# A change to a kernel

A Trainium2 kernel in raw Bass. Each change is traced through the code before it is run; then its result is given, and at the end why.

## The inputs

From the reference program:

~~~python
kernel_name = 'mk_xattn_seq_d2_seqx_r8_ae09c7'
~~~

The reference program's inputs, by name, type and shape:

~~~text
x: float32 [32, 56, 128]
ctx_1024: float32 [32, 1500, 128]
mask_BxS_bf0: bool [32, 56]
L0_xattn_sa_wqkv: float32 [128, 384]
L0_xattn_sa_wproj: float32 [128, 128]
L0_xattn_sa_bproj: float32 [128]
L0_xattn_ed_wkv: float32 [128, 256]
L0_xattn_ed_wq: float32 [128, 128]
L0_xattn_ed_wproj: float32 [128, 128]
L0_xattn_ed_bproj: float32 [128]
L0_xattn_ff_w1: float32 [128, 512]
L0_xattn_ff_b1: float32 [512]
L0_xattn_ff_w2: float32 [512, 128]
L0_xattn_ff_b2: float32 [128]
L0_xattn_ln1_g: float32 [128]
L0_xattn_ln1_b: float32 [128]
L0_xattn_ln2_g: float32 [128]
L0_xattn_ln2_b: float32 [128]
L0_xattn_ln3_g: float32 [128]
L0_xattn_ln3_b: float32 [128]
L1_xattn_Wq: float32 [128, 128]
L1_xattn_bq: float32 [128]
L1_xattn_Wk: float32 [128, 128]
L1_xattn_bk: float32 [128]
L1_xattn_Wv: float32 [128, 128]
L1_xattn_bv: float32 [128]
L1_xattn_Wo: float32 [128, 128]
L1_xattn_bo: float32 [128]
L1_xattn_ln_g: float32 [128]
L1_xattn_ln_b: float32 [128]
~~~

## The kernel

This version passes the check below. Parts that the changes do not touch are left out, as marked.

~~~python
from contextlib import ExitStack, contextmanager
import concourse.bass as bass
from concourse import mybir
from concourse.alu_op_type import AluOpType as ALU
F32 = mybir.dt.float32
F32R = mybir.dt.float32r
U8 = mybir.dt.uint8
ACT = mybir.ActivationFunctionType
AX = mybir.AxisListType
B, T, J, C, H = 32, 56, 1500, 128, 16
D = C // H
FF = 4 * C
GH = 4
G = H // GH
HT = H * T
GT = GH * T
NT = 12
JP = J // NT
JB = J // 3
SM = HT // 128
KROWS = 96 + SM
VH = D + 1
VW = 168
TOK = B * T
PT = 2 * T
NP = B // 2
NU = 8
UT = TOK // NU
UP = UT // PT
UB = B // NU
EPS = 1e-5
MASKED = -1e30
def build(nc, x, ctx, mask, w, out):
    with ExitStack() as stack:
        def sb(name, shape, dt=F32):
            return stack.enter_context(nc.sbuf_tensor(name, shape, dt))
        s = {
            "ident": sb("ident", [128, 128]),
            "head_mask": sb("head_mask", [128, H]),
            "quad_mask": sb("quad_mask", [128, GH]),
            "minus_half": sb("minus_half", [128, NT]),
            "zero_cols": sb("zero_cols", [128, 1]),
            "rows": sb("rows", [PT, 6, C]),
            "cols": sb("cols", [C, 9]),
            "bq_scaled": sb("bq_scaled", [C, 1]),
# ... lines 46 to 52 stand in the diff
        s["wq1"] = sb("wq1", [C, C])
        for layer in (0, 1):
            s[f"wk{layer}"] = sb(f"wk{layer}", [C, C])
            s[f"wv{layer}"] = sb(f"wv{layer}", [C, C])
            s[f"wo{layer}"] = sb(f"wo{layer}", [C, C])
        ps = stack.enter_context(nc.psum_tensor("ps", [128, 8, 512], F32))
        with ExitStack() as own:
            for name, shape in (("wqkv", [C, 3 * C]), ("wproj", [C, C]), ("wproj_heads", [C, GH, C]), ("w1", [C, FF]), ("w2", [C, 4, C]),
                                ("ed_wkv", [C, 2 * C]), ("b1_cols", [C, 4]), ("causal", [128, T]),
                                ("causal_low", [128, T]), ("wq0", [C, C]), ("x_all", [PT, NP, C])):
                s[name] = own.enter_context(nc.sbuf_tensor(name, shape, F32))
            s["pad"] = own.enter_context(nc.sbuf_tensor("pad", [128, NP, T], U8))
            setup(nc, s, own, ps, x, mask, w)
            with ExitStack() as inner:
                inputs = {name: inner.enter_context(nc.sbuf_tensor(name, shape, F32)) for name, shape in (
                    ("a_qT", [C, TOK]), ("a_kT", [C, B, T]), ("a_v", [T, B, C]), ("a_x_b", [PT, NP, C]))}
                with ExitStack() as own:
                    projections_and_ff(nc, s, own, ps, inputs)
                with ExitStack() as own:
                    self_attention(nc, s, own, ps, inputs)
        for layer in (0, 1):
            with ExitStack() as own:
                cross_attention(nc, s, own, ps, ctx, layer)
            with ExitStack() as own:
                after_cross(nc, s, own, ps, layer, out)
@contextmanager
def semaphores(nc, prefix, names):
    m = {n: nc.alloc_semaphore(prefix + n) for n in names}
    yield m
    nc.clear_and_free_semaphores(list(m.values()))
    nc.all_engine_barrier()
def wait_alone(eng, gates, sem, value):
    eng.wait_ge(sem, value)
    eng.sem_inc(gates, 1)
COLS = ["L0_xattn_ln1_g", "L0_xattn_ln1_b", "L0_xattn_ln2_g", "L0_xattn_ln2_b", "L0_xattn_ln3_g",
        "L0_xattn_ln3_b", "L1_xattn_bq", "L1_xattn_bk", "L1_xattn_bv"]
LN1_G, LN1_B, LN2_G, LN2_B, LN3_G, LN3_B, BQ, BK, BV = range(9)
ROWS = ["L0_xattn_sa_bproj", "L0_xattn_ed_bproj", "L0_xattn_ff_b2", "L1_xattn_bo", "L1_xattn_ln_g",
        "L1_xattn_ln_b"]
SA_B, ED_B, FF_B2, BO, LN_G, LN_B = range(6)
SCALE = [C ** -0.5, D ** -0.5]
def setup(nc, s, own, ps, x, mask, w):
    m = own.enter_context(semaphores(nc, "su_", ["loaded", "pad_zeroed", "mask_loaded", "consts", "consts_dve", "bias_ready", "folded"]))
    loaded, consts, consts_dve = m["loaded"], m["consts"], m["consts_dve"]
    bias_ready, folded = m["bias_ready"], m["folded"]
    loads = [
        (s["x_all"][:, :, :], x.rearrange("b t d -> (b t) d").rearrange("(n p) d -> p n d", p=PT)),
        (s["wqkv"][:, :], w["L0_xattn_sa_wqkv"]),
        (s["wproj"][:, :], w["L0_xattn_sa_wproj"]),
        (s["w1"][:, :], w["L0_xattn_ff_w1"]),
        (s["w2"][:, :, :], w["L0_xattn_ff_w2"].rearrange("(k p) n -> p k n", p=C)),
        (s["ed_wkv"][:, :], w["L0_xattn_ed_wkv"]),
        (s["wq0"][:, :], w["L0_xattn_ed_wq"]),
        (s["wo0"][:, :], w["L0_xattn_ed_wproj"]),
        (s["wq1"][:, :], w["L1_xattn_Wq"]),
        (s["wk1"][:, :], w["L1_xattn_Wk"]),
        (s["wv1"][:, :], w["L1_xattn_Wv"]),
        (s["wo1"][:, :], w["L1_xattn_Wo"]),
        (s["b1_cols"][:, :], w["L0_xattn_ff_b1"].rearrange("(k p) -> p k", p=C)),
    ]
    loads += [(s["cols"][:, i:i + 1], w[n].unsqueeze(1)) for i, n in enumerate(COLS)]
    loads += [(s["rows"][:, i, :], w[n].unsqueeze(0).to_broadcast([PT, C])) for i, n in enumerate(ROWS)]
    with nc.Block() as block:
        @block.sync
        def _(sp):
            with nc.allow_non_contiguous_dma("parameters as columns, once"):
                for dst, src in loads[::2]:
                    sp.dma_start(dst, src).then_inc(loaded, 16)
                sp.wait_ge(m["pad_zeroed"], 1)
                for u in range(2):
                    sp.dma_start(s["pad"][64 * u:64 * u + T, :, :],
                                 mask.rearrange("(n u) s -> u n s", u=2)[u:u + 1, :, :].to_broadcast([T, NP, T])
                                 ).then_inc(m["mask_loaded"], 16)
                sp.wait_ge(m["mask_loaded"], 32)
        @block.scalar
        def _(act):
            with nc.allow_non_contiguous_dma("parameters as columns, once"):
                for dst, src in loads[1::2]:
                    act.dma_start(dst, src).then_inc(loaded, 16)
        @block.gpsimd
# ... lines 133 to 164 left out
        def _(dve):
# ... lines 166 to 176 left out
            nc.vector.tensor_tensor(s["rows"][:, FF_B2, :], s["rows"][:, FF_B2, :], s["rows"][:, ED_B, :],
# ... lines 178 to 189 left out
class Counts:
# ... lines 191 to 196 left out
    def part(self, name, item, k):
# ... lines 198 to 204 left out
def projections_and_ff(nc, s, own, ps, inputs):
# ... lines 206 to 211 left out
    per = {"stat": UP, "aggr": UP, "ve_done": 1, "rstd_done": 1, "xhat_done": UP, "transposed": 1, "h1": 1,
           "h3": 1, "k_proj": 1, "q_proj": 1, "v_proj": 1, "kT": 1, "qT": 1, "v": 1, "hidden": 2, "relu": 4,
           "ff_proj": 1, "ff": 1, "gates": 1, "x_b": 1}
    m = Counts(own.enter_context(semaphores(nc, "f_", list(per))), per)
    m.give_credit(nc)
    def statistics(dve, n, u):
        dve.wait_ge(*m.done("xhat_done", n - 2))
        for p in range(UP):
            nc.vector.bn_stats(stats[u][:, p, :],
                               x_all[:, bass.ds(n * UP + p, 1), :].rearrange("p a n -> p (a n)")
                               ).then_inc(m["stat"], 1)
        wait_alone(dve, m["gates"], *m.done("stat", n))
# ... lines 224 to 227 left out
    def normalise(dve, n, u):
        dve.wait_ge(*m.done("rstd_done", n))
        dve.wait_ge(*m.done("transposed", n - 2))
        for p in range(UP):
            nc.vector.tensor_scalar(xhat[u][:, p, :], x_all[:, bass.ds(n * UP + p, 1), :].rearrange("p a n -> p (a n)"),
# ... lines 233 to 239 left out
    def read_keys(dve, n):
        dve.wait_ge(*m.done("k_proj", n))
        nc.vector.tensor_copy(inputs["a_kT"][:, bass.ds(n * UB, UB), :],
                              ps[:, 1, 0:UT].rearrange("p (b t) -> p b t", t=T)).then_inc(m["kT"], 1)
    def read_values(dve, n):
        dve.wait_ge(*m.done("v_proj", n))
        nc.vector.tensor_copy(inputs["a_v"][:, bass.ds(n * UB, UB), :],
                              ps[0:T, 3, :].rearrange("p (b n) -> p b n", n=C)).then_inc(m["v"], 1)
    def read_ff(dve, n):
        dve.wait_ge(*m.done("ff_proj", n))
        nc.vector.tensor_tensor(s["resid"][:, bass.ds(n * UP, UP), :],
                                ps[0:PT, 6, 0:UP * C].rearrange("p (a n) -> p a n", n=C),
                                s["rows"][:, FF_B2, :].unsqueeze(1).to_broadcast([PT, UP, C]), ALU.add
# ... lines 253 to 258 left out
    def add_projection_bias(pool, n):
        nc.gpsimd.tensor_tensor(x_b[:, bass.ds(n * UP, UP), :], x_all[:, bass.ds(n * UP, UP), :],
                                s["rows"][:, SA_B, :].unsqueeze(1).to_broadcast([PT, UP, C]), ALU.add
# ... lines 262 to 267 left out
    def read_queries(act, n):
        act.wait_ge(*m.done("q_proj", n))
        nc.scalar.activation(inputs["a_qT"][:, bass.ds(n * UT, UT)], ps[:, 2, 0:UT], ACT.Copy, scale=SCALE[0]
                             ).then_inc(m["qT"], 1)
    def relu(act, n, u):
        act.wait_ge(*m.done("ff_proj", n - 2))
        for k in range(4):
            if k % 2 == 0:
                act.wait_ge(*m.part("hidden", n, k // 2 + 1))
# ... lines 277 to 292 left out
    def project_values(pe, n, u):
        wait_alone(pe, m["gates"], *m.done("v", n - 1))
# ... lines 295 to 298 left out
    def project_hidden(pe, n, u):
        pe.wait_ge(*m.done("h3", n))
        for k in range(4):
            if k % 2 == 0:
                pe.wait_ge(*m.part("relu", n - 1, k + 2))
# ... lines 304 to 361 left out
def run_steps(eng, step, first, looped, end, count):
    for i in range(first, looped[0]):
# ... lines 364 to 369 left out
def self_attention(nc, s, own, ps, inputs):
# ... lines 371 to 383 left out
    per = {"k_blocked": 2, "q_staged": 1, "v_staged": 1, "scored": 1, "masked": 2, "maximum": 1, "shifted": 1,
# ... lines 385 to 387 left out
           "q_hi_done": 1, "q_lo_done": 1, "resid_done": 1, "gates": 1, "pe_gates": 1, "prepared": 1}
    m = Counts(own.enter_context(semaphores(nc, "a_", list(per))), per)
    m.give_credit(nc)
    def block_keys(pool, j, u):
        pool.wait_ge(*m.done("scored", j - 2))
        for w in range(2):
            nc.gpsimd.tensor_tensor(kblk[u][:, w, :, :],
                                    kT[:, bass.ds(2 * j + w, 1), :].to_broadcast([C, H, T]),
# ... lines 396 to 402 left out
    def extend_residual(pool, j, u):
        pool.wait_ge(*m.done("r1_done", j))
        nc.gpsimd.tensor_tensor(s["resid"][:, bass.ds(j, 1), :], s["resid"][:, bass.ds(j, 1), :],
# ... lines 406 to 411 left out
    def low_queries(pool, j, u):
        pool.wait_ge(*m.done("q_hi_done", j))
        nc.gpsimd.tensor_tensor(s["q_lo"][:, bass.ds(j * PT, PT)], q32[u][:, :],
                                s["q_hi"][:, bass.ds(j * PT, PT)].bitcast(F32), ALU.subtract
# ... lines 416 to 427 left out
    def mask_and_shift(dve, j, u):
        dve.wait_ge(*m.done("scored", j))
        dve.wait_ge(*m.done("exped", j - 2))
        for half in range(2):
            hs = slice(8 * half, 8 * half + 8)
            nc.vector.tensor_tensor(scores[u][:, hs, :], ps[:, 4 + half, 0:8 * T].rearrange("p (h t) -> p h t", t=T),
                                    bias[:, bass.ds(j, 1), :].to_broadcast([128, 8, T]), ALU.add
# ... lines 435 to 442 left out
    def residual_and_statistics(dve, j, u):
# ... lines 444 to 446 left out
        nc.vector.tensor_tensor(r1[u][:, :].unsqueeze(1), ps[0:PT, 7, 0:C].unsqueeze(1),
                                x_b[:, bass.ds(j, 1), :], ALU.add).then_inc(m["r1_done"], 1)
        dve.wait_ge(*m.done("r1_done", j))
        nc.vector.bn_stats(stats[u][:, :], r1[u][:, :]).then_inc(m["stat"], 1)
        wait_alone(dve, m["gates"], *m.done("stat", j))
# ... lines 452 to 454 left out
    def stage_queries(act, j, u):
        act.wait_ge(*m.done("scored", j - 2))
        nc.scalar.activation(q_pair[u][:, :, 0:T], qT[:, bass.ds(j * PT, PT)].rearrange("p (w t) -> p w t", t=T),
                             ACT.Copy).then_inc(m["q_staged"], 1)
    def stage_values(act, j, u):
        act.wait_ge(*m.done("weighed", j - 2))
        nc.scalar.activation(v_pair[u][:, :, :], v_all[:, bass.ds(2 * j, 2), :], ACT.Copy
# ... lines 462 to 465 left out
    def read_probabilities(act, j, u):
        act.wait_ge(*m.done("weighed", j - 2))
        for k in range(TJ):
            act.wait_ge(*m.part("p_turned", j, k + 1))
# ... lines 470 to 482 left out
    def high_queries(act, j, u):
# ... lines 484 to 487 left out
        nc.scalar.activation(s["q_hi"][:, bass.ds(j * PT, PT)], q32[u][:, :], ACT.Copy).then_inc(m["q_hi_done"], 1)
# ... lines 489 to 498 left out
    def turn_probabilities(pe, j, u):
        pe.wait_ge(*m.done("divided", j))
        for k in range(TJ):
            wait_alone(pe, m["pe_gates"], *(m.part("p_read", j, k - 1) if k >= 2 else
                                            m.part("p_read", j - 1, k + TJ - 1)))
# ... lines 504 to 518 left out
    def weigh_values(pe, j, u):
# ... lines 520 to 522 left out
        for w in range(2):
            for g in range(G):
# ... lines 525 to 532 left out
                         ).then_inc(m["q_projected"], 1)
    def gpsimd_step(pool, p, u, has):
        if has(1):
            divide(pool, p + 1, 1 - u)
        if has(3):
            block_keys(pool, p + 3, 1 - u)
        if has(-1):
            extend_residual(pool, p - 1, 1 - u)
            reciprocal_deviation(pool, p - 1, 1 - u)
        if has(-2):
            low_queries(pool, p - 2, u)
    def vector_step(dve, p, u, has):
        if has(-2):
            normalise(dve, p - 2, u)
        if has(1):
            denominators(dve, p + 1, 1 - u)
        if has(-1):
            residual_and_statistics(dve, p - 1, 1 - u)
        if has(2):
            mask_and_shift(dve, p + 2, u)
    def scalar_step(act, p, u, has):
        if has(-1):
            read_weighed(act, p - 1, 1 - u)
        if has(3):
            stage_queries(act, p + 3, 1 - u)
        if has(0):
            read_probabilities(act, p, u)
        if has(1):
            exponential(act, p + 1, 1 - u)
        if has(-2):
            gain(act, p - 2, u)
            high_queries(act, p - 2, u)
        if has(2):
            stage_values(act, p + 2, u)
    def tensor_step(pe, p, u, has):
        if has(0):
            turn_probabilities(pe, p, u)
        if has(-1):
            project_out(pe, p - 1, 1 - u)
        if has(-2):
            transpose_xhat(pe, p - 2, u)
        if has(2):
            score(pe, p + 2, u)
        if has(-2):
            project_queries(pe, p - 2, u)
        if has(0):
            weigh_values(pe, p, u)
    with nc.Block() as block:
        @block.vector
        def _(dve):
            for u in range(2):
                nc.vector.memset(q_pair[u][:, :, :], 0.0).then_inc(m["prepared"], 1)
            nc.vector.scalar_tensor_tensor(out=bias[:, :, :], in0=s["pad"][:, :, :], scalar=MASKED,
                                           in1=s["causal"][:, :].unsqueeze(1).to_broadcast([128, NP, T]),
                                           op0=ALU.mult, op1=ALU.add).then_inc(m["prepared"], 1)
    with nc.Block() as block:
        @block.vector
        def _(dve):
            run_steps(dve, vector_step, -3, (2, NP - 4), NP + 2, NP)
        @block.gpsimd
        def _(pool):
            run_steps(pool, gpsimd_step, -3, (2, NP - 4), NP + 2, NP)
        @block.scalar
        def _(act):
            run_steps(act, scalar_step, -3, (2, NP - 4), NP + 2, NP)
        @block.tensor
        def _(pe):
            run_steps(pe, tensor_step, -3, (2, NP - 4), NP + 2, NP)
def cross_attention(nc, s, own, ps, ctx, layer):
    def sb(name, shape, dt=F32):
        return own.enter_context(nc.sbuf_tensor(f"c{layer}_{name}", shape, dt))
    raw = [sb(f"raw{u}", [JP, NT, C]) for u in range(2)]
    xhat = [sb(f"xhat{u}", [JP, NT, C]) for u in range(2)] if layer == 0 else raw
    stats = sb("stats", [JP, NT, 6])
    mv = sb("mv", [JP, NT, 2])
    ve = sb("ve", [JP, NT])
    rstd = sb("rstd", [JP, NT])
    ctxT = sb("ctxT", [C, J])
    k_hi = sb("k_hi", [C, J], F32R)
    k_lo = sb("k_lo", [C, J], F32R)
# ... lines 613 to 618 stand in the diff
    probs = [sb(f"probs{u}", [JP, HT]) for u in range(2)]
    wk, wv = s[f"wk{layer}"], s[f"wv{layer}"]
    k_bias = s["kv_bias"][:, 0:1] if layer == 0 else s["cols"][:, BK:BK + 1]
    CREDIT = {"scored": 1, "exped": 2, "summed": 2, "sums_read": 1, "transposed": 2, "v_read": 1,
              "copied": 16, "max_scored": 1, "normed": 1, "stats_read": 0}
# ... lines 624 to 635 stand in the diff
    AHEAD = 3 if layer == 0 else 2
    def load(sp, q, u):
        sp.dma_start(raw[u][:, :, :].rearrange("p n d -> p (n d)").unsqueeze(1),
                     ctx_rows[:, bass.ds(q, 1), :]).then_inc(m[f"loaded{u}"], 16)
    def load_ahead(sp, b, u):
        if layer == 0:
            sp.wait_ge(m["normed"], b + 2 + CREDIT["normed"])
        else:
            sp.wait_ge(m["transposed"], 3 * (b + 1) + CREDIT["transposed"])
        load(sp, b + AHEAD, (u + AHEAD) % 2)
    def copy_keys(sp, q, u, first):
        sp.wait_ge(m["k_hi_done"], 3 * (q + 1))
        sp.wait_ge(m["k_lo_done"], 3 * (q + 1))
        if not first:
            sp.wait_ge(m["scored"], 12 * (q - 1) + CREDIT["scored"])
        for part, src in enumerate((k_hi, k_lo, k_hi)):
# ... lines 652 to 663 stand in the diff
        qT = s["q_hi"][:, bass.ds(q * T, T)].bitcast(F32)
        nc.gpsimd.tensor_tensor(q_blk[u][:, :, :], qT.unsqueeze(1).to_broadcast([C, H, T]),
                                s["head_mask"][:, :].unsqueeze(2).to_broadcast([C, H, T]), ALU.mult
                                ).then_inc(m["q_blk_done"], 1)
# ... lines 668 to 677 stand in the diff
    def ones_of_values(pool, u):
        nc.gpsimd.memset(v_op[u][:, :, :], 1.0).then_inc(m["value_ones"], 1)
    def reciprocal_deviation(pool, q):
        pool.wait_ge(m["ve_done"], q + 1)
        nc.gpsimd.tensor_tensor(rstd[:, :], ve[:, :], s["minus_half"][0:JP, :], ALU.pow
                                ).then_inc(m["rstd_done"], 1)
    def normalise_first(dve):
        dve.wait_ge(m["rstd_done"], 1)
        for n in range(NT):
            xh = nc.vector.tensor_scalar(xhat[0][:, n, :], raw[0][:, n, :], mv[:, n, 0:1], rstd[:, n:n + 1],
                                         ALU.subtract, ALU.mult)
        xh.then_inc(m["normed"], 1)
    def normalise(pool, q, u, first):
        reciprocal_deviation(pool, q)
        if not first:
            pool.wait_ge(m["transposed"], 3 * (q - 1) + CREDIT["transposed"])
        nc.gpsimd.tensor_tensor(xhat[u][:, :, :], raw[u][:, :, :],
                                mv[:, :, 0:1].to_broadcast([JP, NT, C]), ALU.subtract
                                ).then_inc(m["centred"], 1)
        pool.wait_ge(m["centred"], q)
        pool.wait_ge(m["rstd_done"], q + 1)
        nc.gpsimd.tensor_tensor(xhat[u][:, :, :], xhat[u][:, :, :],
                                rstd[:, :].unsqueeze(2).to_broadcast([JP, NT, C]), ALU.mult
                                ).then_inc(m["normed"], 1)
    def row_statistics(dve, q, u, tiles):
        if tiles[0] == 0:
            dve.wait_ge(*loaded(q, u))
        for n in tiles:
            nc.vector.bn_stats(stats[:, n, :], raw[u][:, n, :]).then_inc(m["stat"], 1)
    def variances(dve, q, first):
        if not first:
            dve.wait_ge(m["normed"], q + CREDIT["normed"])
        wait_alone(dve, m["gates"], m["stat"], NT * (q + 1))
        for n in range(NT):
            nc.vector.bn_aggr(mv[:, n, :], stats[:, n, :]).then_inc(m["aggr"], 1)
        dve.wait_ge(m["aggr"], NT * (q + 1))
        nc.vector.tensor_scalar(ve[:, :], mv[:, :, 1], EPS, None, ALU.add).then_inc(m["ve_done"], 1)
    def read_ctxT(dve, q, a):
        dve.wait_ge(m["transposed"], 3 * q + a + 1 + CREDIT["transposed"])
        nc.vector.tensor_copy(ctxT[:, JB * a:JB * a + JB], ps[:, 4 + a, 0:JB]).then_inc(m["ctxT_done"], 1)
    def low_keys(dve, q, a, first):
        if a == 0 and not first:
            dve.wait_ge(m["copied"], CPY * q + CREDIT["copied"])
        dve.wait_ge(m["k_hi_done"], 3 * q + a + 1)
        nc.vector.scalar_tensor_tensor(out=k_lo[:, JB * a:JB * a + JB], in0=ps[:, 4 + a, 0:JB],
                                       scalar=k_bias, in1=k_hi[:, JB * a:JB * a + JB].bitcast(F32),
                                       op0=ALU.add, op1=ALU.subtract).then_inc(m["k_lo_done"], 1)
    def maximum(dve, q, i, first):
        dve.wait_ge(m["max_scored"], 3 * SM * q + i + 1 + CREDIT["max_scored"])
        if i == 0 and not first:
            dve.wait_ge(m["negmax_done"], q)
        nc.vector.tensor_reduce(part_max[:, i // 3, i % 3:i % 3 + 1], ps[:, 4 + i % 3, 0:JB], AX.X, ALU.max
                                ).then_inc(m["max_done"], 1)
    def join_maxima(dve, q, first):
        dve.wait_ge(m["max_done"], 3 * SM * (q + 1))
        if not first:
            dve.wait_ge(m["max_turned"], q)
        nc.vector.tensor_reduce(negmax[:, :], part_max[:, :, :], AX.X, ALU.max, negate=True
                                ).then_inc(m["negmax_done"], 1)
    def maxima_rows(dve, q, u):
        dve.wait_ge(m["max_turned"], q + 1)
        nc.vector.tensor_tensor(q_op[u][96:KROWS, :, :, :].rearrange("p g h t -> p (g h t)").rearrange(
                                    "p (a n) -> p a n", n=128),
# ... lines 741 to 747 stand in the diff
    def exponential(act, b, u, n):
        act.wait_ge(m["scored"], NT * b + n + 1 + CREDIT["scored"])
        act.wait_ge(m["summed"], NT * b + n - 1 + CREDIT["summed"])
        k = n % 2
        nc.scalar.activation(probs[k][:, :].rearrange("p (a n) -> p a n", a=2),
                             ps[0:JP, 2 * k:2 * k + 2, 0:2 * GT], ACT.Exp).then_inc(m["exped"], 1)
    def high_keys(act, q, a, first):
        act.wait_ge(m["k_projected"], 3 * q + a + 1)
        if a == 0 and not first:
            act.wait_ge(m["copied"], CPY * q + CREDIT["copied"])
        nc.scalar.activation(k_hi[:, JB * a:JB * a + JB], ps[:, 4 + a, 0:JB], ACT.Identity, bias=k_bias
                             ).then_inc(m["k_hi_done"], 1)
    def ones_of_keys(act, u):
        nc.scalar.activation(k_op[u][96:KROWS, :, :], s["minus_half"][96:KROWS, 0:1].unsqueeze(2).to_broadcast(
                                 [SM, G, J]), ACT.Copy, scale=-2.0).then_inc(m["key_ones"], 1)
    def read_values(act, q, u, a, bank):
        act.wait_ge(m["v_projected"], 3 * q + a + 1)
        nc.scalar.activation(v_op[u][:, 4 * a:4 * a + 4, 0:H * VH].rearrange(
                                 "p n (h e) -> p n h e", e=VH)[:, :, :, 0:D],
                             ps[0:JP, bank, :].rearrange("p (b h d) -> p b h d", b=4, d=D), ACT.Copy
                             ).then_inc(m["v_read"], 1)
    def transpose_ctx(pe, q, u, first):
        pe.wait_ge(*source_ready(q, u))
        for a in range(3):
            if not first:
                pe.wait_ge(m["v_read"], 3 * (q - 1) + a + 1 + CREDIT["v_read"])
            for n in range(4 * a, 4 * a + 4):
                mm = nc.tensor.transpose(ps[:, 4 + a, JP * (n % 4):JP * (n % 4) + JP], xhat[u][:, n, :],
                                         s["ident"][0:JP, 0:JP])
            mm.then_inc(m["transposed"], 1)
    def project_keys(pe, q, a):
        pe.wait_ge(m["ctxT_done"], 3 * q + a + 1)
        nc.tensor.matmul(ps[:, 4 + a, 0:JB], wk[:, :], ctxT[:, JB * a:JB * a + JB],
                         start=True, stop=True).then_inc(m["k_projected"], 1)
    def score_for_max(pe, q, u, i):
        t, a = i // 3, i % 3
        if t == 0:
            pe.wait_ge(m["k_lo_done"], 3 * q + a + 1)
            if a == 0:
                pe.wait_ge(m["q_blk_done"], q + 1)
        else:
            pe.wait_ge(m["max_done"], 3 * SM * q + i - 2)
        rows = q_blk[u][:, :, :].rearrange("p h t -> p (h t)")[:, 128 * t:128 * t + 128]
        nc.tensor.matmul(ps[:, 4 + a, 0:JB], rows, k_hi[:, JB * a:JB * a + JB], start=True, stop=True
                         ).then_inc(m["max_scored"], 1)
    def turn_maxima(pe, q, b):
        pe.wait_ge(m["negmax_done"], q + 1)
        if b is not None:
            pe.wait_ge(m["sums_read"], b + 1 + CREDIT["sums_read"])
        nc.tensor.transpose(ps[0:SM, 7, 0:128], negmax[:, :], s["ident"][:, :]).then_inc(m["max_turned"], 1)
    def project_values(pe, q, a, bank):
        for n in range(4 * a, 4 * a + 4):
            mm = nc.tensor.matmul(ps[0:JP, bank, C * (n % 4):C * (n % 4) + C],
                                  ctxT[:, JP * n:JP * n + JP], wv[:, :], start=True, stop=True)
        mm.then_inc(m["v_projected"], 1)
    def score(pe, b, u, n):
        if n == 0:
            pe.wait_ge(m["copied"], CPY * (b + 1) + CREDIT["copied"])
            pe.wait_ge(m["q_op_done"], G * (b + 1))
            pe.wait_ge(m["max_rows"], b + 1)
        pe.wait_ge(m["exped"], NT * b + n - 1 + CREDIT["exped"])
        for g in range(G):
            mm = nc.tensor.matmul(ps[0:JP, 2 * (n % 2) + g // 2, GT * (g % 2):GT * (g % 2) + GT],
                                  k_op[u][:, g, JP * n:JP * n + JP],
                                  q_op[u][:, g, :, :].rearrange("p h t -> p (h t)"), start=True, stop=True)
        mm.then_inc(m["scored"], 1)
    def weighted_sum(pe, b, u, n):
        if n == 0:
            pe.wait_ge(m["v_read"], 3 * (b + 1) + CREDIT["v_read"])
            pe.wait_ge(m["sums_read"], b + CREDIT["sums_read"])
            pe.wait_ge(m["max_rows"], b + 1)
        pe.wait_ge(m["exped"], NT * b + n + 1 + CREDIT["exped"])
        for c0, c1, v0 in ((0, 3 * T, 0), (3 * T, 4 * T, 3 * VH)):
            for g in range(G):
                mm = nc.tensor.matmul(ps[32 * g:32 * g + 32, 7, c0:c1],
                                      v_op[u][:, n, GH * VH * g + v0:GH * VH * g + v0 + 32],
                                      probs[n % 2][:, GT * g + c0:GT * g + c1],
                                      start=(n == 0 and c0 == 0), stop=(n == NT - 1), skip_group_check=True)
        mm.then_inc(m["summed"], 1)
    T_SLOT, S_SLOT = 0, 3
    K_SLOTS = [[], [0, 1], [2]]
    HIGH_SLOTS = [[], [0, 1], [2]]
    EARLY_TILES, LATE_TILES = range(0, 6), range(6, NT)
    S_COUNT = [3, 2, 3, 2, 3, 2, 2, 2, 2]
    assert sum(S_COUNT) == 3 * SM and S_SLOT + len(S_COUNT) == NT
    def tensor_step(pe, b, u, prepare):
        i = 0
        for n in range(NT):
            score(pe, b, u, n)
            if prepare and n == T_SLOT:
                transpose_ctx(pe, b + 1, 1 - u, False)
            if prepare and n < len(K_SLOTS):
                for a in K_SLOTS[n]:
                    project_keys(pe, b + 1, a)
            if prepare and n >= S_SLOT:
                for _ in range(S_COUNT[n - S_SLOT]):
                    score_for_max(pe, b + 1, 1 - u, i)
                    i += 1
            if n >= 1:
                weighted_sum(pe, b, u, n - 1)
        weighted_sum(pe, b, u, NT - 1)
        if prepare:
            for a in range(3):
                pe.wait_ge(m["max_done"], 3 * SM * (b + 2) - 2 + a)
                project_values(pe, b + 1, a, 4 + a)
                if a == 0:
                    turn_maxima(pe, b + 1, b)
    def scalar_step(act, b, u, prepare):
        for n in range(NT):
            exponential(act, b, u, n)
            if prepare and n < len(HIGH_SLOTS):
                for a in HIGH_SLOTS[n]:
                    high_keys(act, b + 1, a, False)
        if prepare:
            for a in range(3):
                read_values(act, b + 1, 1 - u, a, 4 + a)
    def vector_step(dve, b, u, prepare, ahead, more):
        ahead = ahead and layer == 0
        if prepare:
            for a in range(3):
                read_ctxT(dve, b + 1, a)
        if ahead:
            row_statistics(dve, b + 2, u, LATE_TILES)
        if prepare:
            for a in range(2):
                low_keys(dve, b + 1, a, False)
        if ahead:
            variances(dve, b + 2, False)
        if prepare:
            low_keys(dve, b + 1, 2, False)
# ... lines 878 to 884 stand in the diff
            row_statistics(dve, b + 3, 1 - u, EARLY_TILES)
    def gpsimd_step(pool, b, u, prepare, ahead):
        if prepare:
            block_queries(pool, b + 1, 1 - u, False)
# ... lines 889 to 899 stand in the diff
        @block.gpsimd
        def _(pool):
            for name, credit in CREDIT.items():
                if credit:
                    pool.sem_inc(m[name], credit)
    with nc.Block() as block:
        @block.sync
# ... lines 907 to 922 stand in the diff
            block_queries(pool, 0, 0, True)
            if layer == 0:
                reciprocal_deviation(pool, 0)
            expand_queries(pool, 0, 0, True)
            ones_of_values(pool, 1)
            if layer == 0:
                normalise(pool, 1, 1, True)
            with pool.Fori(0, LOOPED, 2) as b:
                for u in range(2):
                    gpsimd_step(pool, b + u, u, True, True)
            for b in TAIL:
                gpsimd_step(pool, b, b % 2, b + 1 < B, b + 2 < B)
        @block.vector
        def _(dve):
            if layer == 0:
                row_statistics(dve, 0, 0, range(NT))
                variances(dve, 0, True)
                row_statistics(dve, 1, 1, range(NT))
                normalise_first(dve)
                variances(dve, 1, False)
            for a in range(3):
                read_ctxT(dve, 0, a)
            for a in range(3):
                low_keys(dve, 0, a, True)
            for i in range(3 * SM):
                maximum(dve, 0, i, True)
            join_maxima(dve, 0, True)
# ... lines 950 to 956 stand in the diff
            for b in TAIL:
                vector_step(dve, b, b % 2, b + 1 < B, b + 2 < B, b + 3 < B)
        @block.scalar
        def _(act):
            ones_of_keys(act, 0)
            for a in range(3):
                high_keys(act, 0, a, True)
            ones_of_keys(act, 1)
            act.wait_ge(m["value_ones"], 1)
            for a in range(3):
                read_values(act, 0, 0, a, a)
            act.wait_ge(m["value_ones"], 2)
            with act.Fori(0, LOOPED, 2) as b:
                for u in range(2):
                    scalar_step(act, b + u, u, True)
            for b in TAIL:
                scalar_step(act, b, b % 2, b + 1 < B)
        @block.tensor
        def _(pe):
            transpose_ctx(pe, 0, 0, True)
            for a in range(3):
                project_keys(pe, 0, a)
            for i in range(3 * SM):
                score_for_max(pe, 0, 0, i)
                if i % 3 == 2 and i // 3 < 3:
                    project_values(pe, 0, i // 3, i // 3)
            turn_maxima(pe, 0, None)
            pe.wait_ge(m["v_read"], 3 + CREDIT["v_read"])
            pe.wait_ge(m["key_ones"], 2)
            with pe.Fori(0, LOOPED, 2) as b:
                for u in range(2):
                    tensor_step(pe, b + u, u, True)
            for b in TAIL:
                tensor_step(pe, b, b % 2, b + 1 < B)
def after_cross(nc, s, own, ps, layer, out):
    def sb(name, shape, dt=F32):
        return own.enter_context(nc.sbuf_tensor(f"p{layer}_{name}", shape, dt))
    def two(name, shape):
        return [sb(f"{name}{u}", shape) for u in range(2)]
    oT = two("oT", [128, GH, UT])
    rden = two("rden", [PT, UP, G, GH])
    ao = two("ao", [PT, UP, G, GH, D])
    aoT = two("aoT", [C, UT])
    y = two("y", [PT, UP, C])
    yT = two("yT", [C, UT])
    q32 = two("q32", [C, UT])
    stats = two("stats", [PT, UP, 6])
    mv = two("mv", [PT, UP, 2])
    ve = two("ve", [PT, UP])
    rstd = two("rstd", [PT, UP])
    yhat = two("yhat", [PT, UP, C])
    yg = two("yg", [PT, UP, C])
    yb = two("yb", [PT, UP, C])
    names = ["staged", "turned", "rden_done", "ao_done", "ao_tr", "aoT_done", "proj", "y_done", "y_kept",
             "y_tr", "yT_done", "qp", "q_store", "q_hi", "q_low", "st", "ag", "ve_done", "rs",
             "xh", "gained", "offset", "stored0", "stored1", "gates"]
    CREDIT = {"ao_done": 2 * UP, "ao_tr": 1, "proj": 1, "y_tr": 2, "y_kept": 2, "y_done": 1, "q_store": 1,
              "qp": 2, "q_low": 2, "xh": 2 * UP, "gained": 2, "offset": 2, "stored0": 16, "stored1": 16}
    m = own.enter_context(semaphores(nc, f"p{layer}_", names))
    wo = s[f"wo{layer}"]
    v_bias = s["kv_bias"][:, 1:2] if layer == 0 else s["cols"][:, BV:BV + 1]
    wq, q_scale, q_bias = queries(1, s)
    out_pairs = out.rearrange("b t d -> (b t) d").rearrange("(n p) d -> p n d", p=PT)
    def value(name, k):
        return m[name], k + CREDIT.get(name, 0)
    def stage(act, i, u):
        act.wait_ge(*value("turned", UP * (i - 1)))
        nc.scalar.activation(oT[u][:, :, :], s["oT_all"][:, :, bass.ds(i * UT, UT)], ACT.Copy
                             ).then_inc(m["staged"], 1)
    def read_aoT(act, i, u, first):
        act.wait_ge(*value("ao_tr", i + 1))
        if not first:
            act.wait_ge(*value("proj", i - 1))
        nc.scalar.activation(aoT[u][:, :], ps[:, 4 + u, 0:UT], ACT.Identity, bias=v_bias
                             ).then_inc(m["aoT_done"], 1)
    def read_yT(act, i, u):
        act.wait_ge(*value("y_tr", i + 1))
        act.wait_ge(*value("qp", i - 1))
        nc.scalar.activation(yT[u][:, :], ps[:, 7, 0:UT], ACT.Copy).then_inc(m["yT_done"], 1)
    def high_queries(act, i, u):
# ... lines 1037 to 1041 left out
        nc.scalar.activation(s["q_hi"][:, bass.ds(i * UT, UT)], q32[u][:, :], ACT.Copy
                             ).then_inc(m["q_hi"], 1)
    def turn_sums(pe, i, u, first):
        pe.wait_ge(*value("staged", i + 1))
        for p in range(UP):
            if not first:
# ... lines 1048 to 1075 left out
    def normalise_sums(dve, i, u, first):
        if not first:
            dve.wait_ge(*value("ao_tr", i - 1))
        for p in range(UP):
            dve.wait_ge(*value("turned", UP * i + p + 1))
            low = ps[0:PT, 2 * u + p, 0:3 * (128 + VH)].rearrange("p (k f) -> p k f", k=3)[:, :, 0:128].rearrange(
                "p k (g r) -> p k g r", g=G)
            top = ps[0:PT, 2 * u + p, 3 * 128:4 * 128].rearrange("p (g r) -> p g r", g=G)
# ... lines 1084 to 1087 left out
            nc.vector.tensor_tensor(ao[u][:, p, :, 0:3, :].rearrange("p g k d -> p k g d"),
                                    low[:, :, :, 0:D],
                                    rden[u][:, p, :, 0:3].rearrange("p g k -> p k g").unsqueeze(3).to_broadcast(
                                        [PT, 3, G, D]), ALU.mult).then_inc(m["ao_done"], 1)
            nc.vector.tensor_tensor(ao[u][:, p, :, 3, :], top[:, :, 0:D],
                                    rden[u][:, p, :, 3].unsqueeze(2).to_broadcast([PT, G, D]), ALU.mult
                                    ).then_inc(m["ao_done"], 1)
    def add_residual(dve, i, u):
# ... lines 1096 to 1101 left out
        nc.vector.tensor_tensor(y[u][:, :, :], ps[0:PT, 6, 0:UP * C].rearrange("p (a n) -> p a n", n=C),
                                s["resid"][:, bass.ds(i * UP, UP), :], ALU.add).then_inc(m["y_done"], 1)
    def low_queries(dve, i, u):
        dve.wait_ge(*value("q_hi", i + 1))
        nc.vector.tensor_tensor(s["q_lo"][:, bass.ds(i * UT, UT)], q32[u][:, :],
                                s["q_hi"][:, bass.ds(i * UT, UT)].bitcast(F32), ALU.subtract
                                ).then_inc(m["q_low"], 1)
    def variances(dve, i, u):
# ... lines 1110 to 1112 left out
        wait_alone(dve, m["gates"], *value("st", UP * (i + 1)))
# ... lines 1114 to 1123 left out
    def keep_residual(pool, i, u):
        pool.wait_ge(*value("y_done", i + 1))
        nc.gpsimd.tensor_tensor(s["resid"][:, bass.ds(i * UP, UP), :], y[u][:, :, :],
                                s["rows"][:, BO, :].unsqueeze(1).to_broadcast([PT, UP, C]), ALU.add
# ... lines 1128 to 1132 left out
    def gain_and_offset(pool, i, u):
        pool.wait_ge(*value("xh", UP * (i + 1)))
        pool.wait_ge(*value("offset", i - 1))
        nc.gpsimd.tensor_tensor(yg[u][:, :, :], yhat[u][:, :, :],
                                s["rows"][:, LN_G, :].unsqueeze(1).to_broadcast([PT, UP, C]), ALU.mult
# ... lines 1138 to 1140 left out
        nc.gpsimd.tensor_tensor(yb[u][:, :, :], yg[u][:, :, :],
                                s["rows"][:, LN_B, :].unsqueeze(1).to_broadcast([PT, UP, C]), ALU.add
# ... lines 1143 to 1177 left out
    def store(sp, i, u):
        wait_alone(sp, m["gates"], *value("offset", i + 1))
        sp.dma_start(out_pairs[:, bass.ds(i * UP, UP), :], yb[u][:, :, :]).then_inc(m[f"stored{u}"], 16)
# ... lines 1181 to 1187 left out
    with nc.Block() as block:
# ... lines 1189 to 1226 left out
        if layer == 1:
            @block.sync
            def _(sp):
                with sp.Fori(0, LOOPED, 2) as i:
                    for u in range(2):
                        store(sp, i + u, u)
                for i in TAIL:
                    store(sp, i, i % 2)
                for u in range(2):
                    sp.wait_ge(*value(f"stored{u}", 8 * NU))
def kernel(**inputs):
# ... lines 1238 to 1248 left out
    y = nc.dram_tensor("out_0_dram", (B, T, C), F32, kind="ExternalOutput").ap()
# ... lines 1250 to 1252 left out
~~~

## The check

Each version is built for the chip and then run in the instruction-level simulator with its race detector on. The run must end, and the outputs must be finite and agree with the reference within bounds. A version can fail by a data race, a semaphore race, a deadlock, NaN or inf, wrong values, a read of memory that it has not written, or a refusal by the build. The simulator fills memory that was never written with NaN and refuses most reads of bytes that still belong to an earlier tile.

## Change 1, to the kernel above

~~~diff
--- before.py
+++ after.py
@@ -46,7 +46,6 @@
             "kv_bias": sb("kv_bias", [C, 2]),
             "resid": sb("resid", [PT, B // 2, C]),
             "q_hi": sb("q_hi", [C, TOK], F32R),
-            "q_parts": sb("q_parts", [96, G, TOK]),
             "oT_all": sb("oT_all", [128, GH, TOK]),
         }
         s["q_lo"] = s["oT_all"][:, GH - 1, :]
@@ -613,6 +612,7 @@
     k_op = [sb(f"k_op{u}", [KROWS, G, J], F32R) for u in range(2)]
     v_op = [sb(f"v_op{u}", [JP, NT, VW]) for u in range(2)]
     q_blk = [sb(f"q_blk{u}", [C, H, T], F32R) for u in range(2)]
+    q_parts = [sb(f"q_parts{u}", [96, G, T]) for u in range(2)]
     q_op = [sb(f"q_op{u}", [KROWS, G, GH, T], F32R) for u in range(2)]
     part_max = sb("part_max", [128, SM, 3])
     negmax = sb("negmax", [128, SM])
@@ -624,12 +624,14 @@
     names = ["loaded0", "loaded1", "stat", "aggr", "ve_done", "rstd_done", "centred", "normed", "transposed", "ctxT_done",
              "k_projected", "k_hi_done", "k_lo_done", "copied", "q_blk_done", "q_op_done", "max_scored",
              "max_done", "negmax_done", "max_turned", "max_rows", "v_projected", "v_read", "scored", "exped", "summed",
-             "sums_read", "key_ones", "value_ones", "gates", "q_copied"]
+             "sums_read", "key_ones", "value_ones", "gates", "q_copied0", "q_copied1"]
     Q_COPIED = 3 * G * 16
     m = own.enter_context(semaphores(nc, f"c{layer}_", names))
     CPY = 3 * G * 16
     def loaded(q, u):
         return m[f"loaded{u}"], 8 * (q - u) + 16
+    def queries_copied(q, u):
+        return m[f"q_copied{u}"], Q_COPIED // 2 * (q - u) + Q_COPIED
     source_ready = (lambda q, u: (m["normed"], q + 1 + CREDIT["normed"])) if layer == 0 else \
                    loaded
     ctx_rows = ctx.rearrange("b (p n) d -> p b (n d)", p=JP)
@@ -652,12 +654,14 @@
             for g in range(G):
                 sp.dma_start(k_op[u][32 * part:32 * part + 32, g, :].bitcast(F32),
                              src[32 * g:32 * g + 32, :].bitcast(F32)).then_inc(m["copied"], 16)
-    def copy_queries(sp):
+    def copy_queries(sp, q, u, first):
+        if not first:
+            sp.wait_ge(m["q_op_done"], G * (q - 1))
         for part, src in enumerate((s["q_hi"], s["q_hi"], s["q_lo"])):
             for g in range(G):
-                rows = src[32 * g:32 * g + 32, :]
-                sp.dma_start(s["q_parts"][32 * part:32 * part + 32, g, :],
-                             rows if part == 2 else rows.bitcast(F32)).then_inc(m["q_copied"], 16)
+                rows = src[32 * g:32 * g + 32, bass.ds(q * T, T)]
+                sp.dma_start(q_parts[u][32 * part:32 * part + 32, g, :],
+                             rows if part == 2 else rows.bitcast(F32)).then_inc(m[f"q_copied{u}"], 16)
     def block_queries(pool, q, u, first):
         if not first:
             pool.wait_ge(m["max_scored"], 3 * SM * (q - 1) + CREDIT["max_scored"])
@@ -668,10 +672,9 @@
     def expand_queries(pool, q, u, first):
         if not first:
             pool.wait_ge(m["scored"], 12 * (q - 1) + CREDIT["scored"])
-        else:
-            pool.wait_ge(m["q_copied"], Q_COPIED)
+        pool.wait_ge(*queries_copied(q, u))
         for g in range(G):
-            parts = s["q_parts"][:, g, bass.ds(q * T, T)]
+            parts = q_parts[u][:, g, :]
             nc.gpsimd.tensor_tensor(q_op[u][0:96, g, :, :], parts.unsqueeze(1).to_broadcast([96, GH, T]),
                                     s["quad_mask"][0:96, :].unsqueeze(2).to_broadcast([96, GH, T]),
                                     ALU.mult).then_inc(m["q_op_done"], 1)
@@ -741,7 +744,8 @@
                                 ps[0:SM, 7, 0:128].unsqueeze(1).to_broadcast([SM, SM, 128]),
                                 s["ident"][0:SM, 0:SM].unsqueeze(2).to_broadcast([SM, SM, 128]),
                                 ALU.mult).then_inc(m["max_rows"], 1)
-    def read_sums(dve, b):
+    def read_sums(dve, b, u):
+        dve.wait_ge(*queries_copied(b, u))
         dve.wait_ge(m["summed"], NT * (b + 1) + CREDIT["summed"])
         nc.vector.tensor_copy(s["oT_all"][:, :, bass.ds(b * T, T)],
                               ps[:, 7, 0:GT].rearrange("p (k t) -> p k t", t=T)).then_inc(m["sums_read"], 1)
@@ -878,7 +882,7 @@
             for i in range(3 * SM):
                 maximum(dve, b + 1, i, False)
             join_maxima(dve, b + 1, False)
-        read_sums(dve, b)
+        read_sums(dve, b, u)
         if prepare:
             maxima_rows(dve, b + 1, 1 - u)
         if layer == 0 and more:
@@ -889,11 +893,13 @@
             expand_queries(pool, b + 1, 1 - u, False)
         if layer == 0 and ahead:
             normalise(pool, b + 2, u, False)
-    def sync_step(sp, b, u, prepare, load_next):
+    def sync_step(sp, b, u, prepare, load_next, load_queries):
         if load_next:
             load_ahead(sp, b, u)
         if prepare:
             copy_keys(sp, b + 1, 1 - u, False)
+        if load_queries:
+            copy_queries(sp, b + 2, u, False)
     LOOPED = B - 4
     TAIL = range(LOOPED, B)
     with nc.Block() as block:
@@ -907,16 +913,17 @@
         def _(sp):
             load(sp, 0, 0)
             load(sp, 1, 1)
-            copy_queries(sp)
+            copy_queries(sp, 0, 0, True)
+            copy_queries(sp, 1, 1, True)
             if layer == 0:
                 sp.wait_ge(m["normed"], 1 + CREDIT["normed"])
                 load(sp, 2, 0)
             copy_keys(sp, 0, 0, True)
             with sp.Fori(0, LOOPED, 2) as b:
                 for u in range(2):
-                    sync_step(sp, b + u, u, True, True)
+                    sync_step(sp, b + u, u, True, True, True)
             for b in TAIL:
-                sync_step(sp, b, b % 2, b + 1 < B, b + AHEAD < B)
+                sync_step(sp, b, b % 2, b + 1 < B, b + AHEAD < B, b + 2 < B)
         @block.gpsimd
         def _(pool):
             ones_of_values(pool, 0)
@@ -950,7 +957,6 @@
             maxima_rows(dve, 0, 0)
             if layer == 0:
                 row_statistics(dve, 2, 0, EARLY_TILES)
-            dve.wait_ge(m["q_copied"], Q_COPIED)
             with dve.Fori(0, LOOPED, 2) as b:
                 for u in range(2):
                     vector_step(dve, b + u, u, True, True, True)
~~~

### Trace

1. The hunks in order.
 - Globals: the persistent `q_parts` of `[96, G, TOK]` goes.
 - `cross_attention`: `q_parts{0,1}` of `[96, G, T]` are added.
 - Names: `q_copied` becomes `q_copied0/1`, and the helper `queries_copied(q, u)` is new.
 - `copy_queries`: now per batch, gated on `q_op_done`, with a dynamic column slice of `q_hi`/`q_lo`.
 - `expand_queries`: waits every time and reads `q_parts[u]`.
 - `read_sums`: takes `u` and waits for `queries_copied(b, u)`.
 - `vector_step`: passes `u`.
 - `sync_step`: issues `copy_queries(b + 2, u)` last.
 - Prologue: copies for 0 and 1. The tail gets flag `b + 2 < B`.
 - The DVE wait before its loop is removed.

2. Space. The removed tensor took 4·1792·4 = 28672 bytes per partition. The new pair takes 2·4·56·4 = 1792. The footprint falls in both layers, so no sum is needed.

3. Semaphore values. One `copy_queries` issues 3·4 = 12 DMAs of 16, so 192 on `q_copied{u}`. `Q_COPIED // 2 * (q - u) + Q_COPIED` parses as 96·(q−u)+192. For q=0, u=0 it gives 192; q=1, u=1 gives 192; q=2, u=0 gives 384; q=30 gives 3072; q=31, u=1 gives 3072. Sixteen batches per parity times 192 is 3072, so formula and increments agree.

4. Parity. In the loops b starts at 0 and steps by 2. `gpsimd_step(b + u, u)` calls `expand_queries` with `(b+1, 1-u)`: step 0 asks for q=1 on buffer 1, step 1 asks for q=2 on buffer 0 at 384. `sync_step` at step 0 copies q=2 into buffer 0, at step 1 q=3 into buffer 1. `read_sums` at step b uses parity of b. In the tail `b % 2` serves, with LOOPED = 28. Step 28 copies 30, step 29 copies 31, and 30 and 31 copy nothing. Every batch is copied exactly once.

5. Can the copy for q overwrite `q_parts[u]` while Pool still reads batch q−2? The gate is `sp.wait_ge(m["q_op_done"], G * (q - 1))`, and `q_op_done` has no credit. For q=2 it needs 4, all four products of batch 0. For q=17 it needs 64 = batches 0 to 15. For q=31 it needs 120 = batches 0 to 29. Each product increments on its own completion, which the Trainium skill's GPSIMD reference defines as all eight cores finished with writes landed. Copies for q=0 and 1 have no earlier reader. The overwrite is ordered.

6. Can increments of two batches on one semaphore mix? The Trainium skill's DMA page warns that two in-flight transfers sharing a semaphore can satisfy a wait early. Batch q+2 on `q_copied{u}` is issued only after `q_op_done` covers q, and expansion q sits behind `pool.wait_ge(*queries_copied(q, u))`, the full count. So all 192 of batch q precede the first increment of q+2. Within a batch the wait demands all twelve transfers, in whatever order they end. The other parity has its own name. DVE's later wait for the same value can only be met by the same complete group.

7. `s["q_lo"]` is `s["oT_all"][:, GH - 1, :]`, and `read_sums(b)` writes columns b·56 to b·56+55 of all four slots. Formerly one wait before the loop covered every column. Is each column block now read out first? The new `dve.wait_ge(*queries_copied(b, u))` stands directly before the PSUM wait and the copy. For b=0 it demands 192 on `q_copied0`, hence q_lo columns 0..55 were read. The copy of q=2 may run alongside `read_sums(0)`, but reads columns 112..167: disjoint bytes. At b=31 it demands 3072 on `q_copied1`. The removed block carried only that one wait, and no other printed DVE instruction in the loop writes `oT_all` or `q_hi`.

8. Data of the copies. Parts 0 and 1 hold `q_hi`, part 2 `q_lo`, rows 32g..32g+31, now columns q·T. `expand_queries` takes `q_parts[u][:, g, :]`, shape [96, 56], then broadcasts to [96, GH, T]: the same shape and values as the former slice. All 96 partitions are written by the three parts before the first read, so no NaN arrives. Layer 1 gets its q tensors from `after_cross` of layer 0, whose block ends before this one begins.

9. Does the sync queue now deadlock? Step b waits in order: load, keys b+1, then `q_op_done` ≥ 4(b+1), expansion of b. That expansion is in Pool step b−1 (prologue for b=0) and needs copies of b, issued in sync step b−2 or the prologue, plus `scored` for batches up to b−2. The chain points backwards.

10. The reverse side: Pool step b expands b+1 and now needs sync step b−1 finished, which includes `copy_keys(b)`: `k_hi_done` and `k_lo_done` at 3(b+1), and scores through b−1. `low_keys(b, 2)` follows `variances(b+1)` in DVE step b−1, needing `normed` for batch b, made in Pool step b−2. It also needs data b+1, loaded by sync step b−2 in layer 0. Nothing there needs Pool step b. For b=0 the prologue alone matters: `copy_queries` for 0 and 1 come before the `normed` wait and have no waits, so `expand_queries(pool, 0, 0, True)` proceeds, then `normalise(pool, 1, 1, True)`.

11. DVE side: `read_sums(b)` needs copies of b from sync step b−2, which themselves need expansion b−2. Both are behind. In layer 1 `load_ahead` waits for `transposed` 3(b+1)+2, the transposes of batch b, done in tensor step b−1. No cycle there either.

12. Operand legality. Source `src[32g:32g+32, bass.ds(q*T, T)]` keeps partitions in dim 0 and a contiguous 56-element run. `q_hi` is bitcast from F32R to F32 after the dynamic slice, as in `block_queries`, so no cast is asked of a hardware-generated DMA. `q_lo` and the destination are F32. Runs of 224 bytes are slow, not illegal. A register offset on an SBUF source issued from SP is new among the printed lines; the Trainium skill does not say it is refused, nor how many registers twelve such transfers per step need. That stays a small build risk.

13. End of the block: the last copies, q=30 and 31, are waited for by Pool and DVE before they finish, so no increment arrives at `clear_and_free_semaphores`. Stale names: no printed line still uses `q_copied` or `s["q_parts"]`.

14. Weighing: no fault was found. The riskiest new access is the `read_sums` write over `q_lo` columns now that copying is spread through the loop; `dve.wait_ge(*queries_copied(b, u))` closes it, and `q_op_done` closes buffer reuse. The residual doubt is the builder's handling of dynamic SBUF sources. The forecast is a pass.

Verdict before the run: it passes the check (chance of passing: 88 in 100).

### Result

The version passed the check. It also gave the right result on a Trainium2 chip.

## Why change 1 passed

A near version failed with a semaphore race:

~~~text
SemaphoreRace: Pool (I-2569) waits for semaphore $130 c0_q_copied >= 192, which can be met by SP (I-2254) (incremented it to 16), SP (I-2255) (incremented it to 32), SP (I-2256) (incremented it to 48), SP (I-2257) (incremented it to 64), SP (I-2258) (incremented it to 80), SP (I-2259) (incremented it to 96), SP (I-2260) (incremented it to 112), SP (I-2261) (incremented it to 128), SP (I-2262) (incremented it to 144), SP (I-2263) (incremented it to 160), SP (I-2264) (incremented it to 176), SP (I-2265) (incremented it to 192) and also by SP (I-2257) (incremented it to 64), SP (I-2258) (incremented it to 80), SP (I-2259) (incremented it to 96), SP (I-2260) (incremented it to 112), SP (I-2261)  [cut]
~~~

From that version to this one (the hunks that bear on the fault; 2 others are left out):

~~~diff
--- before.py
+++ after.py
@@ -660,5 +662,5 @@
                 rows = src[32 * g:32 * g + 32, bass.ds(q * T, T)]
                 sp.dma_start(q_parts[u][32 * part:32 * part + 32, g, :],
-                             rows if part == 2 else rows.bitcast(F32)).then_inc(m["q_copied"], 16)
+                             rows if part == 2 else rows.bitcast(F32)).then_inc(m[f"q_copied{u}"], 16)
     def block_queries(pool, q, u, first):
         if not first:
@@ -671,5 +673,5 @@
         if not first:
             pool.wait_ge(m["scored"], 12 * (q - 1) + CREDIT["scored"])
-        pool.wait_ge(m["q_copied"], Q_COPIED * (q + 1))
+        pool.wait_ge(*queries_copied(q, u))
         for g in range(G):
             parts = q_parts[u][:, g, :]
@@ -743,6 +745,6 @@
                                 s["ident"][0:SM, 0:SM].unsqueeze(2).to_broadcast([SM, SM, 128]),
                                 ALU.mult).then_inc(m["max_rows"], 1)
-    def read_sums(dve, b):
-        dve.wait_ge(m["q_copied"], Q_COPIED * (b + 1))
+    def read_sums(dve, b, u):
+        dve.wait_ge(*queries_copied(b, u))
         dve.wait_ge(m["summed"], NT * (b + 1) + CREDIT["summed"])
         nc.vector.tensor_copy(s["oT_all"][:, :, bass.ds(b * T, T)],
@@ -881,5 +883,5 @@
                 maximum(dve, b + 1, i, False)
             join_maxima(dve, b + 1, False)
-        read_sums(dve, b)
+        read_sums(dve, b, u)
         if prepare:
             maxima_rows(dve, b + 1, 1 - u)
~~~

The easiest place to break was the completion count. The prologue issues `copy_queries(sp, 0, 0, True)` and `copy_queries(sp, 1, 1, True)` with no wait between them, so 24 DMAs are in flight.

The near version put them all on `c0_q_copied`. Its message shows Pool's wait for 192 being met by I-2254 to I-2265, or by a set starting at I-2257. The list is cut; the missing increments are likely batch 1's. Batch 0 could then be incomplete when `expand_queries` reads it. The Trainium skill's DMA page gives the same rule: two DMAs in flight on one semaphore can fill each other's count, so each in-flight slot needs its own.

Here `.then_inc(m[f"q_copied{u}"], 16)` and `Q_COPIED // 2 * (q - u) + Q_COPIED` split the count by buffer. Batches 0 and 1 each need 192, on different names. On one name, batch q+2 starts only after `sp.wait_ge(m["q_op_done"], G * (q - 1))`, taken with its own q. For batch 2 that is 4, all of batch 0's products, and those follow Pool's wait for the full 192.

The same counts guard `read_sums`: `dve.wait_ge(*queries_copied(b, u))` holds back the overwrite of batch b's `q_lo` columns inside `oT_all`. The kernel before the change had one group of twelve copies and waited for its whole total.

The trace in hindsight. Step 6 decided it, with steps 3 and 5 supplying the counts: separate names, and no second batch on a name before Pool has seen the first in full. Step 7 closed the `q_lo` alias.

Step 10 is false where it says `copy_keys(b)` needs "scores through b−1". Its wait is `12 * (q - 1) + CREDIT["scored"]` with q = b and a credit of 1, so 12(b−1) real increments, batches 0 to b−2. The absence of a cycle stands.

Step 12's doubt, register-offset SBUF sources issued from SP, is settled: the build accepted them, and the separate chip run gave the right result.

To carry over. When one bulk DMA group becomes per-batch copies into two buffers, with a wait for each batch's own count instead of the whole total, check that no two batches in flight increment the same semaphore, and that the next batch on a name is issued only after a wait has seen the previous one's full count.
